# A change to a kernel

A Trainium2 kernel in raw Bass. Each change is traced through the code before it is run; then its result is given, and at the end why.

## The inputs

From the reference program:

~~~python
kernel_name = 'mk_seq_postln_d1_jaxref_r8_3904c6'
_drawn_inputs = setup_inputs
def setup_inputs(seed: int=0):
    np.random.seed(seed)
    _w = jnp.asarray
    def _L0_attn_setup():
        import jax, jax.numpy as jnp
        import numpy as np
        D_MODEL, N_HEADS, BATCH, SEQ = (128, 16, 2, 256)
        def get_freqs(seq, n_dim):
            inv_freq = 1.0 / 10000.0 ** (jnp.arange(0, n_dim, 2, dtype=jnp.float32) / n_dim)
            pos = jnp.arange(seq, dtype=jnp.float32)
            return pos[:, None] * inv_freq[None, :]
        def rope(x, freq):
            cos = jnp.cos(freq)[None, :, None, :]
            sin = jnp.sin(freq)[None, :, None, :]
            x1, x2 = (x[..., ::2], x[..., 1::2])
            r1 = x1 * cos - x2 * sin
            r2 = x1 * sin + x2 * cos
            return jnp.stack([r1, r2], axis=-1).reshape(x.shape)
        key = jax.random.key(seed)
        ks = jax.random.split(key, 5)
        w_scale = 0.01
        return {'x': jax.random.normal(ks[0], (BATCH, SEQ, D_MODEL), dtype=jnp.float32), 'qw': jax.random.normal(ks[1], (D_MODEL, D_MODEL), dtype=jnp.float32) * w_scale, 'kw': jax.random.normal(ks[2], (D_MODEL, D_MODEL), dtype=jnp.float32) * w_scale, 'vw': jax.random.normal(ks[3], (D_MODEL, D_MODEL), dtype=jnp.float32) * w_scale, 'ow': jax.random.normal(ks[4], (D_MODEL, D_MODEL), dtype=jnp.float32) * w_scale}
    _L0_attn_in = _L0_attn_setup()
    def _L0_ffn_setup():
        import jax, jax.numpy as jnp
        import numpy as np
        B, S, D, F, E, K = (4, 256, 128, 512, 4, 2)
        key = jax.random.key(seed)
        k = jax.random.split(key, 6)
        x = jax.random.normal(k[0], (B, S, D), jnp.float32)
        router_w = jax.random.normal(k[1], (D, E), jnp.float32) * D ** (-0.5)
        router_b = jnp.zeros((E,), jnp.float32)
        w1 = jax.random.normal(k[2], (E, D, F), jnp.float32) * 0.02
        w3 = jax.random.normal(k[3], (E, D, F), jnp.float32) * 0.02
        w2 = jax.random.normal(k[4], (E, F, D), jnp.float32) * 0.02
        return {'x': x, 'router_w': router_w, 'router_b': router_b, 'w1': w1, 'w3': w3, 'w2': w2}
    _L0_ffn_in = _L0_ffn_setup()
    _d = {'L0_attn_x': _L0_attn_in['x'], 'L0_attn_qw': _L0_attn_in['qw'], 'L0_attn_kw': _L0_attn_in['kw'], 'L0_attn_vw': _L0_attn_in['vw'], 'L0_attn_ow': _L0_attn_in['ow'], 'L0_ffn_router_w': _L0_ffn_in['router_w'], 'L0_ffn_router_b': _L0_ffn_in['router_b'], 'L0_ffn_w1': _L0_ffn_in['w1'], 'L0_ffn_w3': _L0_ffn_in['w3'], 'L0_ffn_w2': _L0_ffn_in['w2']}
    _x0 = _d['L0_attn_x']
    _d['L0_attn_x'] = jax.random.normal(jax.random.fold_in(jax.random.key(seed), 1), (2, 1024, 128), dtype=_x0.dtype)
    del _x0
    return _d
def setup_inputs(seed=0):
    import zlib
    import numpy as np
    out = dict(_drawn_inputs(seed))
    spreads = {'L0_ffn_router_b': (0.0, 0.8)}
    factors = {'L0_attn_qw': 8.0,
     'L0_attn_kw': 8.0,
     'L0_attn_vw': 8.0,
     'L0_attn_ow': 8.0,
     'L0_ffn_router_w': 8.0,
     'L0_ffn_w1': 6.408,
     'L0_ffn_w3': 6.392,
     'L0_ffn_w2': 6.372}
    for name, (base, spread) in spreads.items():
        noise = np.random.default_rng([zlib.crc32(name.encode()), seed]).standard_normal(out[name].shape)
        drawn = base * np.exp(spread * noise) if base else spread * noise
        out[name] = jnp.asarray(drawn.astype(out[name].dtype))
    for name, factor in factors.items():
        out[name] = (out[name] * factor).astype(out[name].dtype)
    return out
~~~

## The kernel

This version passes the check below. Parts that the changes do not touch are left out, as marked.

~~~python
from contextlib import ExitStack
import numpy as np
import concourse.bass as bass
from concourse import mybir
F32 = mybir.dt.float32
F32R = mybir.dt.float32r
BF16 = mybir.dt.bfloat16
ALU = mybir.AluOpType
ACT = mybir.ActivationFunctionType
AX = mybir.AxisListType
P = 128
B, S, D = 2, 1024, 128
H = 16
DH = D // H
E, F = 4, 512
T = B * S
EPS = 1e-5
GH = 4
QD = P // GH
NG = H // GH
GROUPS = B * NG
CH = 512
NC = S // CH
CHUNKS = T // CH
TI = CH // P
NPR = 2
HR = P // NPR
QB = P // NPR
NB = CH // QB
KT = S // P
PARTS = 3
PRODUCTS = 6
Q_AT = ((2, 5, 1), (1, 6, 4), (0, 1, 1))
K_AT = ((0, 3, 1), (3, 6, 2), (4, 5, 1))
KROWS = PRODUCTS * DH
QROWS = KROWS + PARTS
MASKED = -1e30
LOWEST = -3e38
FT = F // P
UNITS = E * FT
def s_width(j, half):
    return min(CH, QB * (j + 1) - half * CH)
S_UNITS = [(j // NB, prs, j, half) for j in range(S // QB) for half in range(j // NB + 1)
           for prs in (((0, 1),) if NPR * s_width(j, half) <= CH else ((0,), (1,)))]
def t_off(c, kt):
    return P * max(0, kt - TI * c)
def t_heads(c, kt):
    return 2 if CH - t_off(c, kt) > CH // 2 else GH
T_TILES = [(c, kt) for c in range(NC) for kt in range(TI * (c + 1))]
T_UNITS = [(c, kt, h) for c, kt in T_TILES for h in range(GH // t_heads(c, kt))]
T_END = [sum(u[:2] in T_TILES[:t + 1] for u in T_UNITS) for t in range(len(T_TILES))]
NS = len(S_UNITS)
NT = len(T_UNITS)
SEG_S = [sum(u[0] == c for u in S_UNITS) for c in range(NC)]
SEG_T = [sum(u[0] == c for u in T_UNITS) for c in range(NC)]
NPV = len(T_TILES)
SB = 3
TB = 2
HB = 4
PB = 4
C_STEPS = 15
C_AT = [2 + 16 * r // 14 for r in range(C_STEPS)]
PROJ_FIRST = 4
PROJ_AT = (5, 9)
V_AT = 3
T_AT, PV_AT = (30, 31, 32, 33, 34, 35), (34, 36, 37, 38)
LATE_STEPS = 7
LATE_AT = [(0, at) for at in (2, 4, 6, 8, 14, 16, 18, 20, 22, 24, 29, 32, 36)] \
    + [(1, at) for at in (2, 4, 6, 8, 10, 12, 14, 16, 18, 21, 24, 27, 30, 33, 36)]
assert len(LATE_AT) == LATE_STEPS * 4
S_LATE, S_EARLY = 0, 2
MROWS_AT, NORM_AT, MROWS0_AT, NORM0_AT = 2, 4, 9, 11
PV_LAG, PV_LAG_LAST = 2, 3
E_LAST = 3
WARM = 2
RES_FROM = 2
# ... lines 77 to 79 left out
    def s_work(units):
        return sum(60 + len(prs) * s_width(j, half) for _, prs, j, half in units)
    def t_work(units):
        return sum(60 + t_heads(c, kt) * (CH - t_off(c, kt)) for (c, kt, _), _ in units)
# ... lines 84 to 101 left out
    def pv(t):
        c, kt = T_TILES[t]
        return [("PV", c, kt, 0)] + ([("OCOPY", c, 0)] if kt == TI * (c + 1) - 1 else [])
# ... lines 105 to 132 left out
STEADY_ORDER = "ssmttssspssttsspssttsspsstspsttssspmsttsssptsspssttssspssttsspssttsspsnttnpp"
FIRST_ORDER = "ssssmssssnsssststsstsstsssttsspssttsspmsttssspssttsspssttsspssnttppp"
def steady_plan(order, done=0):
# ... lines 136 to 154 left out
PROLOGUE = stage_plan(True, False)
STEADY = steady_plan(STEADY_ORDER)
assert [sum(x[0] == k for x in STEADY) for k in ("S", "T", "PV", "MROWS", "NORM")] == [NS, NT, NPV, 2, 2]
FIRST = steady_plan(FIRST_ORDER, done=TI - 1)
LAST = stage_plan(False, True)
SMALL = sum(x[0] in ("MROWS", "NORM") for x in STEADY)
STAGES = [PROLOGUE, FIRST] + [STEADY] * (GROUPS - 2) + [LAST]
JOBS = [(s, step) for s, plan in enumerate(STAGES) for step in plan if step[0] in ("S", "MROWS", "NORM")]
JOB = {x: i for i, x in enumerate(JOBS)}
NJOBS = len(JOBS)
LAST_JOBS = sum(s < GROUPS for s, _ in JOBS)
def last_score(s, c):
    return JOB[s, ("S", *S_UNITS[sum(SEG_S[:c + 1]) - 1])]
def last_norm(s, c):
    at = [JOB[x] for x in JOBS if x[1][:2] == ("NORM", c) and x[0] <= s
          and (x[0] < s or ("OCOPY", c, 0) in STAGES[s] and STAGES[s].index(x[1]) < STAGES[s].index(("OCOPY", c, 0)))]
    return at[-1] + 1 if at else 0
PIECE = 3 * E * F // (GROUPS - 2)
assert NPV % PB == 0
W2_LAG = 3
EO_STEP = FT - 1 + W2_LAG
TR_STEP = Y_STEP = EO_STEP + 1
STAT_STEP = Y_STEP + UNITS - FT + 1
VAR_STEP = RSTD_STEP = STAT_STEP + 1
Z_STEP = VAR_STEP + 1
HEAD = Z_STEP + 1 - UNITS
assert C_STEPS <= UNITS and Y_STEP + UNITS > Z_STEP
def transformer_block(nc, x_tok, x_feat, qw, kw, vw, ow, router_w, router_b, w_all,
# ... lines 183 to 185 left out
    with ctx:
        def sb(name, shape, dt=F32):
            return ctx.enter_context(nc.sbuf_tensor(name, shape, dt))
        def sem(name):
            return ctx.enter_context(nc.semaphore(name))
        def ps(name, *banks):
            return ctx.enter_context(nc.psum_tensor(name, [P, *banks, CH], F32))
        low = [ps(f"bank{i}") for i in range(2)]
        t_bank = [ps(f"t_bank{i}", 2) for i in range(TB)]
        o_bank, small_bank = ps("o_bank"), ps("small_bank")
        bank = [*low, *(t[:, i, :] for t in t_bank for i in range(2)), o_bank, small_bank]
        job_bank = [low[0], low[1], small_bank]
        def halves(ch, e):
            parts = 2 if (ch, e) == (CHUNKS - 1, E - 1) else 1
            return [slice(k * CH // parts, (k + 1) * CH // parts) for k in range(parts)]
        def ring(s, step):
            return small_bank if s == GROUPS else job_bank[JOB[s, step] % SB]
        q_dram = nc.dram_tensor("q_scratch", (B * H * DH, PRODUCTS, S), BF16).ap()
        k_dram = nc.dram_tensor("k_scratch", (B * H * DH, PRODUCTS, S), BF16).ap()
        z_dram = nc.dram_tensor("zeros", (PARTS, S), BF16).ap()
        turns_sb = sb("turns_sb", [P, 2, S])
        cos_sb, sin_sb = turns_sb[:, 0, :], turns_sb[:, 1, :]
        ident, ident_b = sb("ident", [P, P]), sb("ident_b", [P, P], BF16)
        tri = sb("tri", [P, 2, E * E])
        wqk = sb("wqk", [P, 4, D])
        wv, wo = sb("wv", [P, D]), sb("wo", [P, D])
        rw, rb = sb("rw", [P, E]), sb("rb", [P, E])
        xT = sb("xT", [P, T])
        x_res = sb("x_res", [P, T // P, D])
        w_raw = sb("w_raw", [P, PIECE])
        w_hi, w_lo = sb("w_hi", [P, 3 * E * F], F32R), sb("w_lo", [P, 3 * E * F], F32R)
        by_sb = sb("by_sb", [P, 2, 2, CH])
        by_cos, by_sin = by_sb[:, 0, :, :], by_sb[:, 1, :, :]
        roped = sb("roped", [P, 2, CH])
        q_flat = [sb(f"q_op{u}", [P, NPR * S], F32R) for u in range(2)]
        q_op = [flat[:, :].bitcast(BF16).rearrange("p (c k i q) -> p c k i q", c=NC, i=2, q=QB) for flat in q_flat]
        k_flat = [sb(f"k_op{u}", [P, NPR * S // 2], F32R) for u in range(2)]
        k_op = [flat[:, :].bitcast(BF16).rearrange("p (r t) -> p r t", r=NPR) for flat in k_flat]
        v_op = [sb(f"v_op{u}", [P, KT, GH, QD]) for u in range(2)]
        num = sb("num", [P, PB, GH, CH])
        early = num[:, 0:PB - 1, :, :].rearrange("p i h t -> p (i h t)").bitcast(BF16)\
            .rearrange("p (n r t) -> p n r t", n=2 * CHUNKS, r=PARTS)
        x_slots = x_res[:, :, :].rearrange("p i d -> p (i d)").rearrange("p (n t) -> p n t", t=CH)
        late_turn = [(x_slots[:, 0, :], x_slots[:, 1, :]), (x_slots[:, 2, :], x_slots[:, 3, :]),
                     (by_cos[:, 0, :], by_sin[:, 0, :]), (by_cos[:, 1, :], by_sin[:, 1, :])]
        late_third = roped[:, :, :].rearrange("p n t -> p (n t)").bitcast(BF16).rearrange("p (n t) -> p n t", t=CH)
        def rope_part(n, r):
            if n < 2 * NC:
                return early[:, n, r, :]
            if r == PARTS - 1:
                return late_third[:, n - PROJ_FIRST, :]
            return late_turn[n - PROJ_FIRST][1].bitcast(BF16)[:, r * CH:(r + 1) * CH]
        maxima = sb("maxima", [P, 2, NPR, S // QB])
        neg_max, rest = sb("neg_max", [P, NPR, NB]), sb("rest", [P, NPR, NB])
        max_part = [sb(f"max_part{c}", [P, PARTS, NPR, NB], BF16) for c in range(NC)]
        max_rows = [sb(f"max_rows{c}", [NPR * PARTS * NB, P], BF16) for c in range(NC)]
        o_sb = [sb(f"o_sb{c}", [P, CH]) for c in range(NC)]
        rden = sb("rden", [P, NC, TI, GH])
        merged = sb("merged", [P, GROUPS + 1, S // P, QD])
        v_tok = sb("v_tok", [P, T // P, D])
        mg_w, mg_t, x1_w, x1_tw = (sb(n, [P, CH]) for n in ("mg_w", "mg_t", "x1_w", "x1_tw"))
        resid = sb("resid", [P, CH])
        causal, masked_s = resid, (mg_w, mg_t, x1_w)
        x1 = xT[:, :].rearrange("p (t d) -> p t d", d=D)
        x1_hi = [q_flat[0][:, ch * CH:(ch + 1) * CH] for ch in range(CHUNKS)]
        x1_lo = [k_flat[ch // 2][:, ch % 2 * CH:(ch % 2 + 1) * CH] for ch in range(CHUNKS)]
        stats, mv = sb("stats", [P, TI, 6]), sb("mv", [P, TI, 2])
        veps, rstd, minus_half = sb("veps", [P, TI]), sb("rstd", [P, TI]), sb("minus_half", [P, TI])
        logits = sb("logits", [P, TI, E])
        gt, ge = sb("gt", [P, TI, E, E]), sb("ge", [P, TI, E, E])
        rank, chosen = sb("rank", [P, TI, E]), sb("chosen", [P, TI, E])
        top, gate_w, second = sb("top", [P, TI]), sb("gate_w", [P, TI, E]), sb("second", [P, TI])
        gates = sb("gates", [P, T // P, E])
        hid_hi, hid_lo = q_flat[1][:, :].rearrange("p (n t) -> p n t", n=HB), sb("hid_lo", [P, HB, CH], F32R)
        hid, silu_sb, eo_sb = num[:, 0, :, :], num[:, 1, 0:2, :], num[:, 1, 2:4, :]
        y_sb, z_sb = (num[:, 2, i, :].rearrange("p (i d) -> p i d", i=TI) for i in range(2))
        ld_proj, ld_v, ld_res, ld_small = (sem(n) for n in ("ld_proj", "ld_v", "ld_res", "ld_small"))
        ld_tab = [sem(f"ld_tab{c}") for c in range(NC)]
        ld_x = [sem(f"ld_x{ch}") for ch in range(CHUNKS)]
        ld_w = sem("ld_w")
        zeros_stored = sem("zeros_stored")
        ops_filled = sem("ops_filled")
        q_loaded = [[sem(f"q_loaded{u}{c}") for c in range(NC)] for u in range(2)]
        k_loaded = [[sem(f"k_loaded{u}{c}") for c in range(NC)] for u in range(2)]
        v_laid = [sem(f"v_laid{u}") for u in range(2)]
        rot_ready, proj_ready, turned, roped_ready, rest_ready = (sem(n) for n in (
            "rot_ready", "proj_ready", "turned", "roped_ready", "rest_ready"))
        part_ready = [sem(f"part_ready{r}") for r in range(PARTS)]
        last_z = sem("last_z")
        late_turned, late_step, late_ready = sem("late_turned"), sem("late_step"), sem("late_ready")
        parts_stored = [sem(f"parts_stored{i}") for i in range(CHUNKS)]
        v_proj, v_cleared, v_copied = (sem(n) for n in ("v_proj", "v_cleared", "v_copied"))
        job_ready, job_read = sem("job_ready"), sem("job_read")
        t_ready, t_exped = sem("t_ready"), sem("t_exped")
        masked, pv_done, o_copied = sem("masked"), sem("pv_done"), sem("o_copied")
        max_split, max_joined, split_step, ident_cast = sem("max_split"), sem("max_joined"), sem("split_step"), sem("ident_cast")
        rows_loaded = [sem(f"rows_loaded{c}") for c in range(NC)]
        dve_step = sem("dve_step")
        w_split, w_hi_done, causal_cleared = sem("w_split"), sem("w_hi_done"), sem("causal_cleared")
        c_mg, c_mgt, c_mgs, c_y, c_var, c_rstd, c_x1, c_x1t, c_hi, c_log, c_lo, c_tanh, c_store, c_top = (
            sem(n) for n in ("c_mg", "c_mgt", "c_mgs", "c_y", "c_var", "c_rstd", "c_x1", "c_x1t",
                             "c_hi", "c_log", "c_lo", "c_tanh", "c_store", "c_top"))
        c_done, c_x1s = sem("c_done"), sem("c_x1s")
        f_ab, f_silu, f_hid, f_hi, f_lo, f_eo, f_tr, f_y = (sem(n) for n in (
            "f_ab", "f_silu", "f_hid", "f_hi", "f_lo", "f_eo", "f_tr", "f_y"))
        f_w2 = sem("f_w2")
        c_step, f_step = sem("c_step"), sem("f_step")
        f_var, f_rstd, f_z = sem("f_var"), sem("f_rstd"), sem("f_z")
        out_stored = sem("out_stored")
        def load_table(eng, c):
            cols = slice(c * CH, (c + 1) * CH)
            eng.dma_start(cos_sb[:, cols], cos_t[:, cols]).then_inc(ld_tab[c], 16)
            eng.dma_start(sin_sb[:, cols], sin_t[:, cols]).then_inc(ld_tab[c], 16)
        def load_q(eng, n, u, c):
            for h in range(GH):
                pr, i = divmod(h, 2)
                at = (n * GH + h) * DH
                eng.dma_start(q_op[u][i * HR:i * HR + KROWS, c, pr * NB:(pr + 1) * NB, i, :],
                              q_dram[at:at + DH, :, c * CH:(c + 1) * CH].rearrange("d r t -> (d r) t"))\
                    .then_inc(q_loaded[u][c], 16)
                if n > 1 and pr == 0:
                    eng.dma_start(q_op[u][i * HR + KROWS:i * HR + QROWS, c, :, i, :], z_dram)\
                        .then_inc(q_loaded[u][c], 16)
        def load_k(eng, n, u, c):
            cols = slice(c * CH, (c + 1) * CH)
            by_pair = k_dram[n * GH * DH:(n + 1) * GH * DH, :, cols].rearrange("(p i d) r t -> i (d r) p t", p=NPR, i=2)
            for i in range(2):
                eng.dma_start(k_op[u][i * HR:i * HR + KROWS, :, cols], by_pair[i, :, :, :]).then_inc(k_loaded[u][c], 16)
        block = ctx.enter_context(nc.Block())
        @block.sync
        def _(sp):
            for ch in range(CHUNKS):
                sp.dma_start(xT[:, ch * CH:(ch + 1) * CH], x_feat[:, ch * CH:(ch + 1) * CH]).then_inc(ld_x[ch], 16)
                if ch == 1:
                    load_table(sp, 1)
                if ch == 0:
                    sp.dma_start(wv[:, :], vw).then_inc(ld_v, 16)
            sp.sem_inc(out_stored, 16)
            sp.wait_ge(causal_cleared, 1)
            for dst, src in ((ident[:, :], ident_d), (causal[:, CH - QB:CH], mask_d)):
                sp.dma_start(dst, src).then_inc(ld_small, 16)
            sp.wait_ge(ops_filled, 1)
            sp.dma_start(z_dram, q_op[0][0:PARTS, 0, 0:NB, :, :].rearrange("p k i q -> p (k i q)"))\
                .then_inc(zeros_stored, 16)
            def store(n):
                ch, is_k = divmod(n, 2)
                b, c = divmod(ch, NC)
                dram = k_dram if is_k else q_dram
                for part, (first, end, step) in enumerate((Q_AT, K_AT)[is_k]):
                    copies = len(range(first, end, step))
                    if n < PROJ_FIRST:
                        sp.wait_ge(part_ready[part], n + 1)
                    else:
                        sp.wait_ge(late_ready, n - PROJ_FIRST + 1)
                    sp.dma_start(dram[b * P:(b + 1) * P, first:end:step, c * CH:(c + 1) * CH],
                                 rope_part(n, part).unsqueeze(1).broadcast_to([P, copies, CH]))\
                        .then_inc(parts_stored[ch], 16)
            for n in range(2):
                store(n)
            sp.wait_ge(parts_stored[0], 2 * PARTS * 16)
            load_q(sp, 0, 0, 0)
            for n in range(2, 2 * NC):
                store(n)
            sp.wait_ge(parts_stored[1], 2 * PARTS * 16)
            load_q(sp, 0, 0, 1)
            sp.wait_ge(ops_filled, 4)
            for c in range(NC):
                load_q(sp, 1, 1, c)
                load_k(sp, 1, 1, c)
            def send_rows(s, step, to):
                c = step[1]
                sp.wait_ge(job_read, SB + JOB[s, step] + 1)
                for i in range(2):
                    sp.dma_start(q_op[to][i * HR + KROWS:i * HR + QROWS, c, :, i, :],
                                 max_rows[c][:, i * QB:(i + 1) * QB])\
                        .then_inc(rows_loaded[c], 16)
            send_rows(0, next(step for step in PROLOGUE if step[0] == "MROWS"), 0)
            sp.wait_ge(zeros_stored, 16)
            for dst, src in ((wo[:, :], ow), (rw[:, :], router_w),
                             (tri[:, :, :], tri_d), (rb[:, :], router_b.partition_broadcast(P))):
                sp.dma_start(dst, src).then_inc(ld_small, 16)
            def stage(plan, s, u, load=False):
                n = s - 1
                v = 1 - u
                for step in plan:
                    if step[0] == "MROWS":
                        send_rows(s, step, u if step[1] == 0 else v)
                    if not load:
                        continue
                    if step == ("T", 1, 0, 0, 0):
                        sp.wait_ge(t_ready, NT * n + SEG_T[0])
                        if s + 1 == NG:
                            for ch in range(NC, CHUNKS):
                                sp.wait_ge(parts_stored[ch], 2 * PARTS * 16)
                        load_q(sp, s + 1, v, 0)
                        if s == 2:
                            for block_n in range(PROJ_FIRST, 2 * CHUNKS):
                                store(block_n)
                    if step == ("T", 1, TI, 0, 0):
                        sp.wait_ge(t_ready, NT * n + T_END[2 * TI - 1])
                        load_k(sp, s + 1, v, 0)
                        sp.wait_ge(w_split, 1 + n)
                        sp.dma_start(w_raw[:, :], w_all[:, bass.ds(n * PIECE, PIECE)]).then_inc(ld_w, 16)
                    if step == ("END",):
                        sp.wait_ge(t_ready, NT * n + NT)
                        load_q(sp, s + 1, v, 1)
                        load_k(sp, s + 1, v, 1)
            for s in range(1, GROUPS + 1):
                stage(STAGES[s], s, s % 2, load=s < GROUPS - 1)
            for ch in range(0, CHUNKS):
                tiles = TI // 2 if ch == CHUNKS - 1 else TI
                sp.wait_ge(f_z, 1 + ch + 1)
                sp.dma_start(out[ch * CH:ch * CH + tiles * P, :].rearrange("(t p) d -> p t d", p=P), z_sb[:, 0:tiles, :])\
                    .then_inc(out_stored, 16)
            sp.wait_ge(out_stored, 16 * (CHUNKS + 1) + 16)
        @block.gpsimd
        def _(pool):
            for credit in (w_split,):
                pool.sem_inc(credit, 1)
            pool.memset(q_flat[0][:, :].bitcast(F32), 0.0).then_inc(ops_filled, 1)
            pool.memset(k_op[0][:, :, :], 1.0).then_inc(ops_filled, 1)
            def third_part(n):
                pool.wait_ge(part_ready[1], n + 1)
                pool.tensor_tensor(rope_part(n, 2), roped[:, n % 2, :], rope_part(n, 1),
                                   ALU.subtract).then_inc(part_ready[2], 1)
            def late_block(k):
                n, r = PROJ_FIRST + k // LATE_STEPS, k % LATE_STEPS
                at = n - PROJ_FIRST
                cols = slice(n // 2 % NC * CH, (n // 2 % NC + 1) * CH)
                by_cos, by_sin = late_turn[at]
                if r == 0:
                    pool.wait_ge(late_turned, at + 1)
                    ins = pool.tensor_tensor(by_cos, by_cos, cos_sb[:, cols], ALU.mult)
                if r == 1:
                    ins = pool.tensor_tensor(by_sin, by_sin, sin_sb[:, cols], ALU.mult)
                if r >= 2:
                    pool.wait_ge(late_step, k)
                if k == LATE_STEPS - 1:
                    pool.wait_ge(part_ready[2], PROJ_FIRST)
                if r == 2:
                    ins = pool.tensor_tensor(by_cos, by_cos, by_sin, ALU.add)
                if r in (3, 5):
                    ins = pool.tensor_copy(rope_part(n, (r - 3) // 2), by_cos)
                if r == 4:
                    ins = pool.tensor_tensor(by_cos, by_cos, rope_part(n, 0), ALU.subtract)
                if r == 6:
                    ins = pool.tensor_tensor(rope_part(n, 2), by_cos, rope_part(n, 1), ALU.subtract)
                ins.then_inc(late_step, 1)
                if r == 6:
                    pool.wait_ge(late_step, k + 1)
                    pool.sem_inc(late_ready, 1)
            def sum_of_turns(n):
                pool.wait_ge(turned, n + 1)
                if n >= 2:
                    pool.wait_ge(part_ready[2], n - 1)
                pool.tensor_tensor(roped[:, n % 2, :], by_cos[:, n % 2, :], by_sin[:, n % 2, :], ALU.add)\
                    .then_inc(roped_ready, 1)
            pool.memset(q_flat[1][:, :].bitcast(F32), 0.0).then_inc(ops_filled, 1)
            pool.memset(k_op[1][:, :, :], 1.0).then_inc(ops_filled, 1)
            pool.memset(o_sb[NC - 1][:, :], 1.0).then_inc(ops_filled, 1)
            pool.memset(minus_half[:, :], -0.5).then_inc(ops_filled, 1)
            def lay_v(g, b, u):
                pool.tensor_copy(v_op[u][:, :, :, 0:DH],
                                 v_tok[:, bass.ds(b * KT, KT), bass.ds(g * GH * DH, GH * DH)]
                                 .rearrange("p k (h d) -> p k h d", h=GH)).then_inc(v_laid[u], 1)
            def split_max(s, c):
                first = 5 * (NC * s + c)
                top = maxima[:, 0, :, c * NB:(c + 1) * NB]
                def then(ins, k):
                    ins.then_inc(split_step, 1)
                    pool.wait_ge(split_step, first + k)
                if c > 0:
                    pool.wait_ge(max_joined, s + 1)
                else:
                    pool.wait_ge(job_read, SB + last_score(s, c) + 1)
                part = max_part[c]
                then(pool.tensor_scalar(neg_max[:, :, :], top, -1.0, None, ALU.mult), 1)
                then(pool.tensor_copy(part[:, 0, :, :], neg_max[:, :, :]), 2)
                then(pool.tensor_tensor(rest[:, :, :], neg_max[:, :, :], part[:, 0, :, :], ALU.subtract), 3)
                then(pool.tensor_copy(part[:, 1, :, :], rest[:, :, :]), 4)
                then(pool.tensor_tensor(part[:, 2, :, :], rest[:, :, :], part[:, 1, :, :], ALU.subtract), 5)
                pool.sem_inc(max_split, 1)
            def stage(plan, n, u, split=False):
                done = 0
                for step in plan:
                    if step[0] == "S":
                        done += 1
                        if done in (SEG_S[0], NS):
                            split_max(n + 1, done // NS)
                        if (n + 1, done) in LATE_AT:
                            late_block(LATE_AT.index((n + 1, done)))
                    if 0 <= n < GROUPS - 1 and step == ("T", 1, 1, 0, 0):
                        pool.wait_ge(pv_done, PB + NPV * n)
                        lay_v((n + 1) % NG, (n + 1) // NG, u)
                    if step[0] == "C":
                        between(0, step[1], first=True)
                    if step[0] == "E":
                        experts(0, step[1])
                    if step[0] != "T":
                        continue
                    _, c, kt, h, ahead = step
                    if kt >= TI * c and h + 1 == GH // t_heads(c, kt):
                        t = T_TILES.index((c, kt))
                        off = t_off(c, kt)
                        pool.wait_ge(t_exped, TB + NT * (n + ahead) + T_END[t])
                        tile = num[:, t % PB, :, off:off + P]
                        pool.affine_select(out=tile, in_=tile, compare_op=ALU.is_ge, fill=0.0, base=0,
                                           pattern=[[0, GH], [1, P]], channel_multiplier=-1)\
                            .then_inc(masked, 1)
                    if split and step == ("T", 1, 0, 1, 0):
                        pool.wait_ge(w_hi_done, n)
                        pool.tensor_tensor(w_lo[:, bass.ds((n - 1) * PIECE, PIECE)], w_raw[:, :],
                                           w_hi[:, bass.ds((n - 1) * PIECE, PIECE)].bitcast(F32), ALU.subtract)\
                            .then_inc(w_split, 1)
            for n in range(2, PROJ_FIRST):
                sum_of_turns(n)
                if n > 2:
                    third_part(n - 1)
            third_part(PROJ_FIRST - 1)
            pool.wait_ge(v_cleared, 4)
            pool.wait_ge(v_copied, NC)
            lay_v(0, 0, 0)
            stage(PROLOGUE, -1, 0)
            for n in range(GROUPS - 1):
                stage(STAGES[n + 1], n, 1 - n % 2, split=n > 0)
            def between(ch, r, first=False):
                if first and r == 9:
                    pool.wait_ge(c_x1, 1 + ch + 1)
                    pool.tensor_copy(x1[:, ch * TI:(ch + 1) * TI, :].rearrange("p i d -> p (i d)"), x1_w[:, :])\
                        .then_inc(c_store, 1)
                if r == 3:
                    pool.wait_ge(c_var, ch + 1)
                    pool.tensor_tensor(rstd[:, :], veps[:, :], minus_half[:, :], ALU.pow).then_inc(c_rstd, 1)
            def experts(ch, n):
                if 1 <= n <= UNITS and not (ch == CHUNKS - 1 and n == UNITS):
                    m = n - 1
                    pool.wait_ge(f_hi, ch * UNITS + m + 1)
                    pool.wait_ge(f_w2, ch * UNITS + m + 1)
                    pool.tensor_tensor(hid_lo[:, m % HB, :], hid[:, m % HB, :], hid_hi[:, m % HB, :].bitcast(F32),
                                       ALU.subtract).then_inc(f_lo, 1)
                if n == RSTD_STEP:
                    pool.wait_ge(f_var, ch + 1)
                    pool.tensor_tensor(rstd[:, :], veps[:, :], minus_half[:, :], ALU.pow).then_inc(f_rstd, 1)
                if ch == CHUNKS - 1 and n == Z_STEP:
                    pool.wait_ge(out_stored, ch * 16 + 16)
                    pool.wait_ge(f_rstd, ch + 1)
                    for i in range(TI // 2, TI):
                        ins = pool.tensor_scalar(z_sb[:, i, :], y_sb[:, i, :], mv[:, i, 0:1], rstd[:, i:i + 1],
                                                 ALU.subtract, ALU.mult)
                    ins.then_inc(last_z, 1)
            pool.wait_ge(ops_filled, 6)
            stage(LAST, GROUPS - 1, 0)
            for n in range(E_LAST, HEAD):
                experts(0, n)
            for i in range(0, CHUNKS - 1):
                for n in range(HEAD, HEAD + UNITS):
                    if n >= UNITS:
                        experts(i + 1, n - UNITS)
                    experts(i, n)
                    between(i + 1, n - HEAD)
            for n in range(HEAD, Z_STEP + 1):
                experts(CHUNKS - 1, n)
        @block.scalar
        def _(act):
            for w, i in ((qw, 0), (kw, 2)):
                act.dma_start(wqk[:, i, :], w).then_inc(ld_proj, 16)
            load_table(act, 0)
            for credit in (c_hi, c_mgs, c_store, o_copied):
                act.sem_inc(credit, 1)
            act.wait_ge(ld_proj, 32)
            for i in (0, 2):
                pair = wqk[:, i, :].rearrange("p (n two) -> p n two", two=2)
                turn = wqk[:, i + 1, :].rearrange("p (n two) -> p n two", two=2)
                act.activation(turn[:, :, 0], pair[:, :, 1], ACT.Copy, scale=-1.0)
                act.activation(turn[:, :, 1], pair[:, :, 0], ACT.Copy).then_inc(rot_ready, 1)
            def copy_v(ch):
                act.wait_ge(v_proj, ch + 1)
                act.activation(v_tok[:, ch * TI:(ch + 1) * TI, :].rearrange("p k d -> p (k d)"),
                               bank[2][:, :], ACT.Copy).then_inc(v_copied, 1)
            def second_part(n):
                act.wait_ge(rest_ready, n + 1)
                act.activation(rope_part(n, 1), roped[:, n % 2, :], ACT.Copy).then_inc(part_ready[1], 1)
            def first_part(n):
                act.wait_ge(roped_ready, n + 1)
                act.activation(rope_part(n, 0), roped[:, n % 2, :], ACT.Copy).then_inc(part_ready[0], 1)
            def copy_turns(n):
                act.wait_ge(proj_ready, n + 1)
                pair, at = 3 + 2 * (n % 2), n - PROJ_FIRST
                act.activation(late_turn[at][0], bank[pair][:, :], ACT.Copy)
                act.activation(late_turn[at][1], bank[pair + 1][:, :], ACT.Copy).then_inc(late_turned, 1)
            for n in range(2):
                first_part(n)
                second_part(n)
            copy_v(0)
            copy_v(1)
            first_part(2)
            act.wait_ge(parts_stored[0], 2 * PARTS * 16)
            act.wait_ge(ops_filled, 2)
            load_k(act, 0, 0, 0)
            second_part(2)
            first_part(3)
            copy_v(2)
            act.wait_ge(ld_small, 16 * 2)
            act.activation(ident_b[:, :], ident[:, :], ACT.Copy).then_inc(ident_cast, 1)
            copy_turns(4)
            second_part(3)
            copy_turns(5)
            copy_v(3)
            act.wait_ge(roped_ready, PROJ_FIRST)
            copy_turns(6)
            act.wait_ge(parts_stored[1], 2 * PARTS * 16)
            load_k(act, 0, 0, 1)
            copy_turns(7)
            for ch in range(NC):
                act.wait_ge(parts_stored[ch], 2 * PARTS * 16)
            act.sem_inc(t_exped, TB)
            def stage(plan, n, split=False):
                scale = float(DH) ** -0.5
                for step in plan:
                    if split and step == ("T", 1, 0, 0, 0):
                        act.wait_ge(ld_w, n * 16)
                        act.activation(w_hi[:, bass.ds((n - 1) * PIECE, PIECE)], w_raw[:, :], ACT.Copy)\
                            .then_inc(w_hi_done, 1)
                    if step[0] == "T":
                        _, c, kt, h, ahead = step
                        k = NT * (n + ahead) + T_UNITS.index((c, kt, h))
                        t = NPV * ahead + T_TILES.index((c, kt))
                        off, heads = t_off(c, kt), t_heads(c, kt)
                        act.wait_ge(t_ready, k + 1)
                        if h == 0:
                            act.wait_ge(pv_done, NPV * n + t + 1)
                        each = heads // 2
                        act.activation(num[:, t % PB, :, off:CH].rearrange("p (k i) t -> p i k t", i=2)[:, :, h:h + each, :],
                                       t_bank[k % TB][:, :, 0:each * (CH - off)]
                                       .rearrange("p i (k t) -> p i k t", k=each),
                                       ACT.Exp, scale=scale).then_inc(t_exped, 1)
                    if step[0] == "OCOPY":
                        _, c, ahead = step
                        act.wait_ge(pv_done, PB + NPV * (n + ahead) + (TI if c == 0 else NPV))
                        act.wait_ge(job_ready, last_norm(n + 1, c))
                        act.activation(o_sb[c][:, :], o_bank[:, :], ACT.Copy).then_inc(o_copied, 1)
                        if RES_FROM <= n < RES_FROM + CHUNKS and c == 0:
                            ch = n - RES_FROM
                            if ch == 0:
                                act.wait_ge(parts_stored[NC], 2 * PARTS * 16)
                            act.dma_start(x_res[:, ch * TI:(ch + 1) * TI, :],
                                          x_tok[ch * CH:(ch + 1) * CH, :].rearrange("(t p) d -> p t d", p=P))\
                                .then_inc(ld_res, 16)
                    if step[0] == "C" and step[1] == 12:
                        between(0, 0, 0, step[1])
                    if step[0] == "E":
                        experts_hi(0, step[1])
                        experts_silu(0, step[1])
            for n in range(-1, GROUPS - 1):
                stage(STAGES[n + 1], n, split=n > 0)
            def between(ch, b, c, r):
                turns = bank[7]
                if r == 0:
                    act.wait_ge(job_read, SB + NJOBS)
                    act.wait_ge(c_mgt, 1 + ch)
                    act.activation(mg_w[:, :].rearrange("p (i g r) -> p i g r", i=TI, g=NG),
                                   merged[:, bass.ds(b * NG + 1, NG), bass.ds(c * TI, TI), :]
                                   .rearrange("p g i r -> p i g r"), ACT.Copy).then_inc(c_mg, 1)
                if r == 1:
                    act.wait_ge(c_mgt, 1 + ch + 1)
                    act.wait_ge(c_y, 1 + ch)
                    act.activation(mg_t[:, :], turns[:, :], ACT.Copy).then_inc(c_mgs, 1)
                if r == 7:
                    act.wait_ge(c_x1t, 1 + ch + 1)
                    act.activation(x1_hi[ch], turns[:, :], ACT.Copy).then_inc(c_hi, 1)
                if r == 8:
                    act.wait_ge(c_log, 1 + ch)
                    act.wait_ge(c_lo, 1 + ch + 1)
                    act.activation(x1_tw[:, :], turns[:, :], ACT.Copy).then_inc(c_x1s, 1)
                if r == 9:
                    act.wait_ge(c_x1, 1 + ch + 1)
                    act.activation(x1[:, bass.ds(ch * TI, TI), :].rearrange("p i d -> p (i d)"), x1_w[:, :], ACT.Copy)\
                        .then_inc(c_store, 1)
                if r == 12:
                    act.wait_ge(c_top, 1 + ch + 1)
                    act.wait_ge(c_done, ch * 2 + 1)
                    act.activation(gate_w[:, :, :], logits[:, :, :], ACT.Tanh).then_inc(c_tanh, 1)
            def experts_hi(ch, n):
                if 1 <= n <= UNITS:
                    m = n - 1
                    act.wait_ge(f_hid, ch * UNITS + m + 1 + 2)
                    act.wait_ge(f_w2, ch * UNITS + m + 1)
                    act.activation(hid_hi[:, m % HB, :], hid[:, m % HB, :], ACT.Copy).then_inc(f_hi, 1)
            def experts_silu(ch, n):
                if n < UNITS:
                    act.wait_ge(f_ab, ch * UNITS + n + 1)
                    act.wait_ge(f_hid, ch * UNITS + n + 1)
                    act.activation(silu_sb[:, n % 2, :], bank[2 * (n % 2)][:, :], ACT.Silu).then_inc(f_silu, 1)
                if n >= EO_STEP and (n - EO_STEP) % FT == 0 and n < EO_STEP + UNITS:
                    e = (n - EO_STEP) // FT
                    act.wait_ge(f_w2, ch * UNITS + (FT * (e + 1) + HB))
                    act.wait_ge(f_tr, ch * E + e + 1)
                    for half in halves(ch, e):
                        act.activation(eo_sb[:, e % 2, half], bank[4 + e % 2][:, half], ACT.Copy).then_inc(f_eo, 1)
            act.sem_inc(f_eo, 2)
            stage(LAST, GROUPS - 1)
            for n in range(E_LAST, HEAD):
                experts_hi(0, n)
                experts_silu(0, n)
            for i in range(0, CHUNKS - 1):
                for n in range(HEAD, HEAD + UNITS):
                    if n == HEAD + 1:
                        between(i + 1, (i + 1) // NC, (i + 1) % NC, 1)
                    experts_hi(i, n)
                    if n >= UNITS:
                        experts_hi(i + 1, n - UNITS)
                    if n != HEAD + 1:
                        between(i + 1, (i + 1) // NC, (i + 1) % NC, n - HEAD)
                    experts_silu(i, n)
                    if n >= UNITS:
                        experts_silu(i + 1, n - UNITS)
            for n in range(HEAD, Z_STEP + 1):
                experts_hi(CHUNKS - 1, n)
                experts_silu(CHUNKS - 1, n)
            act.wait_ge(last_z, 1)
            act.dma_start(out[T - CH // 2:T, :].rearrange("(t p) d -> p t d", p=P), z_sb[:, TI // 2:TI, :])\
                .then_inc(out_stored, 16)
        @block.vector
        def _(dve):
            dve.memset(causal[:, 0:CH - QB], 0.0).then_inc(causal_cleared, 1)
            for credit in (c_lo, c_done, c_x1, c_top, f_y, f_z):
                dve.sem_inc(credit, 1)
            steps = [0]
            def step_done(ins, looped=None):
                steps[0] += 1
                ins.then_inc(dve_step, 1)
                dve.wait_ge(dve_step, steps[0])
# ... lines 718 to 725 left out
            def first_rest(n):
                dve.wait_ge(part_ready[0], n + 1)
                dve.tensor_tensor(roped[:, n % 2, :], roped[:, n % 2, :], rope_part(n, 0), ALU.subtract)\
                    .then_inc(rest_ready, 1)
            def turns_of(n):
                c = n // 2 % NC
                cols = slice(c * CH, (c + 1) * CH)
                pair = 3 + 2 * (n % 2)
                if n in (0, 2):
                    dve.wait_ge(ld_tab[n // 2], 32)
                dve.wait_ge(proj_ready, n + 1)
                if n >= 2:
                    dve.wait_ge(roped_ready, n - 1)
                dve.tensor_tensor(by_cos[:, n % 2, :], bank[pair][:, :], cos_sb[:, cols], ALU.mult)
                dve.tensor_tensor(by_sin[:, n % 2, :], bank[pair + 1][:, :], sin_sb[:, cols], ALU.mult)\
                    .then_inc(turned, 1)
            def sum_of_turns(n):
                dve.wait_ge(turned, n + 1)
                dve.tensor_tensor(roped[:, n % 2, :], by_cos[:, n % 2, :], by_sin[:, n % 2, :], ALU.add)\
                    .then_inc(roped_ready, 1)
            def third_part(n):
                dve.wait_ge(part_ready[1], n + 1)
                dve.tensor_tensor(rope_part(n, 2), roped[:, n % 2, :], rope_part(n, 1), ALU.subtract)\
                    .then_inc(part_ready[2], 1)
# ... lines 750 to 762 left out
            def stage(plan, s, chain):
                seen, done = set(), 0
                for step in plan:
                    if step[0] == "S":
                        _, c, prs, j, half = step
                        width = s_width(j, half)
                        if s > 0 and c not in seen:
                            seen.add(c)
                            dve.wait_ge(max_split, NC * (s - 1) + c + 1)
                        job = JOB[s, step]
                        dve.wait_ge(job_ready, job + 1)
                        for i, pr in enumerate(prs):
                            at = slice(i * width, (i + 1) * width)
                            if half == c:
                                if j == 0 and i == 0 and plan is PROLOGUE:
                                    dve.wait_ge(ld_small, 16 * 2)
                                ins = dve.tensor_tensor_reduce(
                                    masked_s[job % SB][:, at], ring(s, step)[:, at], causal[:, CH - width:CH],
                                    1.0, LOWEST, ALU.add, ALU.max, maxima[:, half, pr, j:j + 1])
                            else:
                                ins = dve.tensor_reduce(maxima[:, half, pr, j:j + 1], ring(s, step)[:, at],
                                                        AX.X, ALU.max)
                        ins.then_inc(job_read, 1)
                        done += 1
                        if done == NS:
                            dve.wait_ge(job_read, SB + last_score(s, 1) + 1)
                            dve.tensor_tensor(maxima[:, 0, :, NB:2 * NB], maxima[:, 0, :, NB:2 * NB],
                                              maxima[:, 1, :, NB:2 * NB], ALU.max).then_inc(max_joined, 1)
                    if step[0] == "MROWS":
                        _, c, use = step
                        dve.wait_ge(job_ready, JOB[s, step] + 1)
                        dve.tensor_copy(max_rows[c][:, :], ring(s, step)[0:NPR * PARTS * NB, 0:P]).then_inc(job_read, 1)
                    if step[0] == "NORM":
                        _, c, use = step
                        slot = s - 1 if c == NC - 1 and use < SMALL - 1 else s
                        view = ring(s, step)[:, :].rearrange("p (i h r) -> p i h r", i=TI, h=GH)
                        dve.wait_ge(job_ready, JOB[s, step] + 1)
                        dve.reciprocal(rden[:, c, :, :], view[:, :, :, DH]).then_inc(dve_step, 1)
                        dve.wait_ge(dve_step, chain + 1)
                        chain = chain + 1
                        dve.tensor_tensor(
                            merged[:, bass.ds(slot, 1), c * TI:(c + 1) * TI, :]
                            .rearrange("p g i (h d) -> p (g i) h d", h=GH),
                            view[:, :, :, 0:DH], rden[:, c, :, :].unsqueeze(3).broadcast_to([P, TI, GH, DH]),
                            ALU.mult).then_inc(job_read, 1)
                    if step[0] == "C":
                        between(0, step[1], first=True)
                    if step[0] == "E":
                        experts(0, step[1])
# ... lines 812 to 817 left out
            def statistics(src, step_sem):
                for i in range(TI):
                    dve.bn_stats(stats[:, i, :], src(i)).then_inc(step_sem, 1)
            def variance(step_sem, chain, var_sem):
                for i in range(TI):
                    dve.wait_ge(step_sem, chain + (i + 1))
                    dve.bn_aggr(mv[:, i, :], stats[:, i, :]).then_inc(step_sem, 1)
                dve.wait_ge(step_sem, chain + 2 * TI)
                dve.tensor_scalar(veps[:, :], mv[:, :, 1], EPS, None, ALU.add).then_inc(var_sem, 1)
            def normalise(src, dst, done_sem, tiles=TI):
                for i in range(tiles):
                    ins = dve.tensor_scalar(dst(i), src(i), mv[:, i, 0:1], rstd[:, i:i + 1], ALU.subtract, ALU.mult)
                ins.then_inc(done_sem, 1)
            def between(ch, r, first=False):
                C_CHAIN = 1 + 2 * TI + 12
                turns = bank[0] if first else bank[7]
                def then(ins, k):
                    ins.then_inc(c_step, 1)
                    dve.wait_ge(c_step, ch * C_CHAIN + k)
# ... lines 837 to 957 left out
        def _(pe):
# ... lines 959 to 964 left out
            def project(n):
                ch, is_k = divmod(n, 2)
                if 2 <= n < PROJ_FIRST + 2:
                    pe.wait_ge(turned, n - 1)
                if n >= PROJ_FIRST + 2:
                    pe.wait_ge(late_turned, n - PROJ_FIRST - 1)
                if not is_k:
                    pe.wait_ge(ld_x[ch], 16)
                for turn in range(2):
                    ins = pe.matmul(bank[3 + 2 * (n % 2) + turn][:, :], wqk[:, 2 * is_k + turn, :],
                                    xT[:, ch * CH:(ch + 1) * CH], start=True, stop=True)
                ins.then_inc(proj_ready, 1)
            def project_v(ch):
                if ch == 0:
                    pe.wait_ge(ld_v, 16)
                else:
                    pe.wait_ge(ld_x[ch], 16)
                    pe.wait_ge(v_copied, ch)
                for i in range(TI):
                    ins = pe.matmul(bank[2][:, i * D:(i + 1) * D],
                                    xT[:, ch * CH + i * P:ch * CH + (i + 1) * P], wv[:, :], start=True, stop=True)
                ins.then_inc(v_proj, 1)
# ... lines 987 to 996 left out
            def stage(plan, s, u, turn_u):
# ... lines 998 to 1000 left out
                def once(semaphore, value, key):
                    if key not in seen:
                        seen.add(key)
                        pe.wait_ge(semaphore, value)
                for step in plan:
# ... lines 1006 to 1057 left out
                    if step[0] == "MROWS":
# ... lines 1059 to 1061 left out
                        pe.wait_ge(job_read, JOB[s, step] + (SB if s == GROUPS else 1))
                        pe.matmul(ring(s, step)[0:NPR * PARTS * NB, 0:P],
                                  max_part[c][:, :, :, :].rearrange("p r i j -> p (r i j)"), ident_b[:, :],
                                  start=True, stop=True).then_inc(job_ready, 1)
# ... lines 1066 to 1158 left out
def kernel(**inputs):
# ... lines 1160 to 1182 left out
    args = [nc.dram_tensor(f"in_{n}", a.shape, mybir.dt.from_np(a.dtype), kind="ExternalInput").ap()
            for n, a in arrays.items()]
    out = nc.dram_tensor("out_tokens", (T, D), F32, kind="ExternalOutput").ap()
# ... lines 1186 to 1189 left out
~~~

## The check

Each version is built for the chip and then run in the instruction-level simulator with its race detector on. The run must end, and the outputs must be finite and agree with the reference within bounds. A version can fail by a data race, a semaphore race, a deadlock, NaN or inf, wrong values, a read of memory that it has not written, or a refusal by the build. The simulator fills memory that was never written with NaN and refuses most reads of bytes that still belong to an earlier tile.

## Change 1, to the kernel above

~~~diff
--- before.py
+++ after.py
@@ -273,7 +273,7 @@
         part_ready = [sem(f"part_ready{r}") for r in range(PARTS)]
         last_z = sem("last_z")
         late_turned, late_step, late_ready = sem("late_turned"), sem("late_step"), sem("late_ready")
-        parts_stored = [sem(f"parts_stored{i}") for i in range(CHUNKS)]
+        parts_stored = [[sem(f"parts_stored{i}{x}") for x in "qk"] for i in range(CHUNKS)]
         v_proj, v_cleared, v_copied = (sem(n) for n in ("v_proj", "v_cleared", "v_copied"))
         job_ready, job_read = sem("job_ready"), sem("job_read")
         t_ready, t_exped = sem("t_ready"), sem("t_exped")
@@ -339,14 +339,14 @@
                         sp.wait_ge(late_ready, n - PROJ_FIRST + 1)
                     sp.dma_start(dram[b * P:(b + 1) * P, first:end:step, c * CH:(c + 1) * CH],
                                  rope_part(n, part).unsqueeze(1).broadcast_to([P, copies, CH]))\
-                        .then_inc(parts_stored[ch], 16)
+                        .then_inc(parts_stored[ch][is_k], 16)
             for n in range(2):
                 store(n)
-            sp.wait_ge(parts_stored[0], 2 * PARTS * 16)
+            sp.wait_ge(parts_stored[0][0], PARTS * 16)
             load_q(sp, 0, 0, 0)
             for n in range(2, 2 * NC):
                 store(n)
-            sp.wait_ge(parts_stored[1], 2 * PARTS * 16)
+            sp.wait_ge(parts_stored[1][0], PARTS * 16)
             load_q(sp, 0, 0, 1)
             sp.wait_ge(ops_filled, 4)
             for c in range(NC):
@@ -376,7 +376,8 @@
                         sp.wait_ge(t_ready, NT * n + SEG_T[0])
                         if s + 1 == NG:
                             for ch in range(NC, CHUNKS):
-                                sp.wait_ge(parts_stored[ch], 2 * PARTS * 16)
+                                for stored in parts_stored[ch]:
+                                    sp.wait_ge(stored, PARTS * 16)
                         load_q(sp, s + 1, v, 0)
                         if s == 2:
                             for block_n in range(PROJ_FIRST, 2 * CHUNKS):
@@ -579,7 +580,7 @@
             copy_v(0)
             copy_v(1)
             first_part(2)
-            act.wait_ge(parts_stored[0], 2 * PARTS * 16)
+            act.wait_ge(parts_stored[0][1], PARTS * 16)
             act.wait_ge(ops_filled, 2)
             load_k(act, 0, 0, 0)
             second_part(2)
@@ -593,11 +594,12 @@
             copy_v(3)
             act.wait_ge(roped_ready, PROJ_FIRST)
             copy_turns(6)
-            act.wait_ge(parts_stored[1], 2 * PARTS * 16)
+            act.wait_ge(parts_stored[1][1], PARTS * 16)
             load_k(act, 0, 0, 1)
             copy_turns(7)
             for ch in range(NC):
-                act.wait_ge(parts_stored[ch], 2 * PARTS * 16)
+                for stored in parts_stored[ch]:
+                    act.wait_ge(stored, PARTS * 16)
             act.sem_inc(t_exped, TB)
             def stage(plan, n, split=False):
                 scale = float(DH) ** -0.5
@@ -627,7 +629,8 @@
                         if RES_FROM <= n < RES_FROM + CHUNKS and c == 0:
                             ch = n - RES_FROM
                             if ch == 0:
-                                act.wait_ge(parts_stored[NC], 2 * PARTS * 16)
+                                for stored in parts_stored[NC]:
+                                    act.wait_ge(stored, PARTS * 16)
                             act.dma_start(x_res[:, ch * TI:(ch + 1) * TI, :],
                                           x_tok[ch * CH:(ch + 1) * CH, :].rearrange("(t p) d -> p t d", p=P))\
                                 .then_inc(ld_res, 16)
~~~

### Trace

1. The diff by hunk.
 - Declaration: `parts_stored` goes from 4 semaphores to 4 pairs, `[ch][0]` for q and `[ch][1]` for k.
 - `store`: increments `parts_stored[ch][is_k]`. The waits before `load_q(sp, 0, 0, 0)` and `load_q(sp, 0, 0, 1)` become `[0][0] >= 48` and `[1][0] >= 48`.
 - SP stage, `s + 1 == NG`: waits on both members for chunks 2 and 3.
 - Scalar: the waits before `load_k(act, 0, 0, 0)` and `load_k(act, 0, 0, 1)` become `[0][1] >= 48` and `[1][1] >= 48`.
 - Scalar: the loop before `t_exped` waits on both members for chunks 0 and 1.
 - Scalar: the `x_res` load waits on both members of chunk `NC` = 2.
 - No buffer, shape or PSUM bank changes.

2. Names and counts. `for x in "qk"` gives `parts_stored0q` to `parts_stored3k`, eight distinct names. The printed declarations come to roughly a hundred semaphores, and four more stay under the 256 on the core, of which some are reserved. `is_k` comes from `divmod(n, 2)` and is 0 or 1, a legal index. The left-out lines are unchanged by the diff.

3. Values. `store(n)` issues one DMA per part, three in all, each adding 16. n=0 raises `[0][0]` to 48, n=1 raises `[0][1]` to 48, n=3 raises `[1][1]` to 48, n=7 raises `[3][1]` to 48. Every new wait asks for `PARTS * 16` = 48, the full total. No wait is unreachable, and none can be met by a mix of partial counts, because 48 is reached only when all three DMAs have posted all their increments. This closes both deadlock and semaphore race for these semaphores.

4. `load_q(sp, 0, 0, 0)`: which bytes does it read? `q_dram[at:at + DH, :, 0:512]` for at = 0, 8, 16, 24. These are written by `store(0)`: `q_dram[0:128, first:end:step, 0:512]`. Q_AT gives products 2,3,4 / 1,5 / 0, so all six are covered. The wait `[0][0] >= 48` closes it. `load_q(sp, 0, 0, 1)` reads columns 512:1024, written by `store(2)`, and `[1][0] >= 48` closes that.

5. Destination of that load. It writes `q_op[0]` partitions 0..47 and 64..111, and the earlier `z_dram` store reads partitions 0..2. No wait on `zeros_stored` stands between. The `z_dram` store is issued before `store(0)` on the same SP queue. The Trainium skill's DMA page says that when a later descriptor on a queue completes, the earlier one has finished reading. `store(0)` spans 128 partitions, hence all 16 engines, and its completion is still awaited. The ordering is as good as before the change: a read followed by a write.

6. Scalar's `load_k(act, 0, 0, 0)` reads `k_dram[0:32, :, 0:512]`, written by `store(1)` with K_AT products 0,1,2 / 3,5 / 4. `[0][1] >= 48` orders it, and `ops_filled >= 2` orders the memset of `k_op[0]`. `load_k(act, 0, 0, 1)` reads columns 512:1024 from `store(3)`, and `[1][1] >= 48` orders it. Both are sound without the q count, since no byte of `q_dram` is read.

7. The `num` alias. `early` lies in `num[:, 0:3]` and holds all parts of n = 0..3. The Exp writes over it. Scalar waits for `[0][0]`, `[0][1]`, `[1][0]`, `[1][1]` at 48 before `act.sem_inc(t_exped, TB)`, so all twelve reads are complete. The `x_res` alias: `late_turn[0]` and `[1]` use slots 0..3, which are n = 4 and 5, chunk 2. Both members of `parts_stored[NC]` are awaited, closing that overwrite.

8. Batch 1 loads. At `s + 1 == NG` SP waits for chunks 2 and 3, both members. `load_q` and the later `load_k` for group 4 follow. Closed for q and for k alike.

9. Which other loads relied on the old combined waits? After `load_q(sp, 0, 0, 1)` comes `sp.wait_ge(ops_filled, 4)`, then `load_q(sp, 1, 1, c)` and `load_k(sp, 1, 1, c)` for c = 0, 1. Formerly SP had passed `parts_stored[0] >= 96` and `parts_stored[1] >= 96`, covering the k stores. Now it has passed only `[0][0]` and `[1][0]`.
 - c=0: `load_k(sp, 1, 1, 0)` reads `k_dram[32:64, :, 0:512]`, written by `store(1)`. The 16-engine `store(2)` was issued later and is awaited in full. The skill describes the semaphore increment as a strongly ordered write that lands after every earlier write from that engine, so `store(1)` is covered indirectly.
 - c=1: `load_k(sp, 1, 1, 1)` reads `k_dram[32:64, :, 512:1024]`, written by `store(3)`, whose three DMAs cover rows 0..127 and those same columns. `store(3)` was issued after `store(2)`, so no completion of `store(2)` speaks for it.

10. Does another wait on SP cover `store(3)`? `ops_filled >= 4` is met by Pool's four memsets, which precede any dependence on a store. The waits inside `store(3)`, `part_ready[0..2] >= 4`, order its sources and not its completion. The loads in between are `load_q(0,0,1)`, `load_q(1,1,0)`, `load_k(1,1,0)` and `load_q(1,1,1)`, and none is awaited. Scalar waits for `[1][1]`, but SP waits on nothing that Scalar signals afterwards before this load.

11. Does the shared queue order them? Both are SP DMAs through DRAM, a read after a write. The skill states that a DMA reading bytes an earlier DMA writes can see stale data even on the same engine and queue, and that only the completion semaphore orders them. The case in step 5 was the other kind, a read finished before a later write, so it does not cover this one. The pair `store(3)` write and `load_k(sp, 1, 1, 1)` read of `k_dram` is unordered.

12. Later groups: group 2 is loaded in stage 1, after `t_ready >= SEG_T[0]`. Its T units for group 0 use k loaded by Scalar. For chunk 1 the load stands at `END`, after T units that need `k_op[0]` chunk 1, which came after `[1][1]`. The PE waits are left out here, so this is not relied on. The group 1 load stays the earliest exposed one.

13. Weighing. Counts, names, aliases and Scalar's waits hold. The one fault is the removed k half of SP's wait ahead of `load_k(sp, 1, 1, 1)`. Values would probably still be right, since `store(3)` has many DMAs issued behind it before that load. A detector that takes one queue as strictly ordered would let it through. One that requires the completion semaphore reports a data race on `k_dram`. The forecast is a data race, with real doubt about how the detector treats a shared queue.

Verdict before the run: it fails with a data race (chance of passing: 42 in 100).

### Result

The version failed with a data race.

~~~text
RaceCondition: Single-core race (core 0)
READ(k_scratch) without proper synchronization with prior op WRITE(k_scratch) that updates parts_stored1k to 16, but this READ only waited on parts_stored1k >= 0. Both are SDMA packets (numbered per (queue, engine) ring, over the whole run, in the order their producers registered them): prior is packets on HWDGE queue of SP (qSPDynamicHW) engines 0,1,2,3,4,5,6,7,8,9,10,11,12,13,14,15 (#23 on engine 0); current is packets on HWDGE queue of SP (qSPDynamicHW) engines 0,1,2,3,4,5,6,7,8,9,10,11,12,13,14,15 (#40 on engine 0): the two DMAs spray these bytes over their engines differently (or the simu [cut]
Prior Instruction I-89 :  SP DMACopy wait:S[part_ready0]>=4 out=[dt.bfloat16@k_scratch_set+512:[[6144, 128], [1024, 3], [1, 512]]] in=[dt.bfloat16@num_set+4608:[[16384, 128], [0, 3], [1, 512]]] queue=qSPDynamicHW mode=Copy oob_is_err=True cce_op=AluOpType.bypass single_packet=False ant_dge_precooked=True  update:S[parts_stored1k]+=16
Current Instruction I-110 :  SP DMACopy out=[dt.bfloat16@k_op1_set+512:[[2048, 48], [1024, 2], [1, 512]]] in=[dt.bfloat16@k_scratch_set+197120:[[1024, 48], [98304, 2], [1, 512]]] queue=qSPDynamicHW mode=Copy oob_is_err=True cce_op=AluOpType.bypass single_packet=False ant_dge_precooked=True  update:S[k_loaded11]+=16
~~~

## Trying a fix

Steps 9 to 11 found this. `I-89` is part 0 of `store(3)`, and `I-110` the i = 0 half of `load_k(sp, 1, 1, 1)`: offset 197120 = 32 * 6144 + 512. A repair needs SP to await `parts_stored[c][1] >= 48` before each group 1 k load.

~~~diff
--- before.py
+++ after.py
@@ -352,4 +352,5 @@
             for c in range(NC):
                 load_q(sp, 1, 1, c)
+                sp.wait_ge(parts_stored[c][1], PARTS * 16)
                 load_k(sp, 1, 1, c)
             def send_rows(s, step, to):
~~~

Both k loads of group 1 now follow full completion of `store(1)` and `store(3)`, and SP's later loads for groups 2 and 3 inherit that order. The three DMAs of each store precede the wait, and 3 * 16 = 48 is reachable, so no deadlock comes in. The q loads keep their own earlier waits. The remaining risk is a second race, hidden by the first, on a source or destination that the old combined wait covered. Chance of passing: 92 in 100.

The patched version passed the check.

The run confirms the forecast: with both waits in, no second race showed; it was not run on a chip. The patch cures the fault and keeps the split. SP now holds `load_k(sp, 1, 1, 1)` and what follows until `store(3)` has landed. The wait at c = 0 makes explicit the order step 9 derived; no run tested it alone. By that derivation the repair needs only the wait at c = 1, so the sentence before the patch that asks for one before each group 1 k load asks for more than is needed. The printed lines show no other place to mend.

## Why change 1 failed

The deciding rule is in the Trainium skill's DMA page: a DMA that reads what an earlier DMA wrote needs the earlier one's completion semaphore, whatever queue or engine they share. Before the change, `sp.wait_ge(parts_stored[1], 2 * PARTS * 16)` before `load_q(sp, 0, 0, 1)` needed q and k stores alike, so it also protected the later group 1 load. A chip could read stale k rows there; not run.

The trace in hindsight. The forecast was right, and by the true cause. Steps 9 to 11 decided it, and they hold.

The result settles the doubt of step 13: the detector does not take one shared queue as ordering these two DMAs. For c = 0, step 9 relied on the strongly ordered increments of `store(2)`. The message names only the c = 1 pair, and the patched version waits at both. Step 12 noted left-out PE waits and did not rest on them.

To carry over. When one completion semaphore is split in two, list every later access on each waiting queue that relied on the combined total, not just the load right after the wait, and check that each still waits for the half that covers its bytes, or for something ordered after that half's completion.
